# A change to a kernel

A Trainium2 kernel in Tile for eight cores. Each change is traced through the code before it is run; then its result is given, and at the end why.

## The inputs

From the reference program:

~~~python
kernel_name = 'mk_recurrent_d2_jaxref_r8_4d415b'
~~~

The reference program's inputs, by name, type and shape, before any split over the cores:

~~~text
L0_attn_x: bfloat16 [4, 512, 128]
L0_attn_global_token: bfloat16 [1, 1, 128]
L0_attn_qkv_w: bfloat16 [384, 128]
L0_attn_proj_w: bfloat16 [128, 128]
L0_attn_proj_b: bfloat16 [128]
L0_ffn_router_weight: bfloat16 [8, 128]
L0_ffn_router_bias: bfloat16 [8]
L0_ffn_gate_up_proj: bfloat16 [8, 128, 512]
L0_ffn_gate_up_bias: bfloat16 [8, 512]
L0_ffn_down_proj: bfloat16 [8, 256, 128]
L0_ffn_down_bias: bfloat16 [8, 128]
L1_attn_w_qkv: bfloat16 [3072, 128]
L1_attn_w_out: bfloat16 [128, 1024]
L1_attn_rel_bias: bfloat16 [255, 16]
L1_ffn_router_W: bfloat16 [128, 15]
L1_ffn_router_b: bfloat16 [15]
L1_ffn_sW1: bfloat16 [128, 128]
L1_ffn_sb1: bfloat16 [128]
L1_ffn_sW2: bfloat16 [128, 128]
L1_ffn_sb2: bfloat16 [128]
L1_ffn_eW1: bfloat16 [15, 128, 128]
L1_ffn_eb1: bfloat16 [15, 128]
L1_ffn_eW2: bfloat16 [15, 128, 128]
L1_ffn_eb2: bfloat16 [15, 128]
~~~

## The kernel

This version passes the check below. Parts that the changes do not touch are left out, as marked.

~~~python
import numpy as np
import ml_dtypes
from concourse import bass, mybir
F32 = mybir.dt.float32
F16 = mybir.dt.float16
BF16 = mybir.dt.bfloat16
AF = mybir.ActivationFunctionType
ALU = mybir.AluOpType
AX = mybir.AxisListType
MASK = -30000.0
GROUPS = [list(range(8))]
SILU7 = float(7.0 * 1.702 / (1.0 + np.exp(-7.0 * 1.702)))
def input_shard_spec():
    return {"L0_attn_x": (("core_a", "core_b"), None, None)}
def _consts():
    c = {}
    c["i16"] = np.eye(128, dtype=np.float16)
    j = np.zeros((128, 128), np.float16)
    for r in range(64):
        j[r, 63 - r] = 1.0
        j[64 + r, 64 + 63 - r] = 1.0
    bm = np.zeros((128, 16), np.float16)
# ... lines 23 to 29 left out
    bmpad = np.zeros((128, 4, 16), np.float16)
# ... lines 31 to 41 left out
    ka, qb = kaq[:, :, 0:513], kaq[:, :, 513:770]
# ... lines 43 to 47 left out
        ka[par, 4, 0] = MASK
# ... lines 49 to 64 left out
def kernel(tc, ins, outs):
    nc = tc.nc
    out = outs[0]
    C = {k: nc.inline_tensor(v, name="kc_" + k) for k, v in _consts().items()}
    pid = nc.partition_id()
    par = pid % 2
    bat = pid // 2
    import contextlib
    ctx = contextlib.ExitStack()
    with ctx:
        W = ctx.enter_context(tc.tile_pool(name="w", bufs=1))
        A = ctx.enter_context(tc.tile_pool(name="a", bufs=1))
        T = ctx.enter_context(tc.tile_pool(name="t", bufs=3))
        PB = ctx.enter_context(tc.tile_pool(name="pb", bufs=3, space=bass.MemoryType.PSUM))
        PM = ctx.enter_context(tc.tile_pool(name="pm", bufs=2, space=bass.MemoryType.PSUM))
        def pbig(dt=F32):
            return PB.tile([128, 1024], dt, name="big", tag="big")
        def pmm(shape=(128, 512), dt=F32):
            return PM.tile(list(shape), dt, name="mm", tag="mm")
        def th(a):
            return a.tensor if hasattr(a, "tensor") else a
        mm = nc.tensor.matmul
        V = nc.vector
        mhalf = W.tile([128, 4], F32, name="mhalf")
        V.memset(mhalf[:], -0.5)
        ones16 = W.tile([128, 256], F16, name="ones16")
        V.memset(ones16[:], 1.0)
        dummy = W.tile([128, 1], F32, name="dummy")
        nc.scalar.activation(dummy[:], mhalf[:, 0:1], AF.Exp)
        warm = pbig()
        for _ in range(20):
            mm(warm[:, 0:256], lhsT=ones16[:, 0:128], rhs=ones16[:], start=True, stop=True)
        x = ins["L0_attn_x"]
        xn_t = A.tile([128, 4, 128], BF16, name="x_nat")
# ... lines 99 to 101 left out
        def load(name, shape, src, eng=nc.sync, dt=BF16):
            t = W.tile(shape, dt, name=name)
            eng.dma_start(out=t[:], in_=src)
            return t
# ... lines 106 to 108 left out
        ka = kaq[:, 0:513]
        qb = kaq[:, 513:770]
        gT = load("gT", [128, 1], ins["L0_attn_global_token"].rearrange("a b c -> c (a b)"), nc.scalar)
# ... lines 112 to 114 left out
        bm128 = pk[:, 0:16]
        bmpad = pk[:, 16:80].rearrange("p (g m) -> p g m", g=4)
        selm = pk[:, 80:592].rearrange("p (g m) -> p g m", g=4)
        j16 = pk[:, 592:720]
        sel = load("sel", [128, 64], C["sel"][bass.ds(par, 1), :, :].rearrange("a p u -> (a p) u"), nc.gpsimd)
        bv = load("bv", [16, 16, 32], C["bv"].rearrange("p (g m) -> p g m", g=16), nc.scalar, F16)
        pw0 = load("pw0", [128, 128], ins["L0_attn_proj_w"][:, :], nc.scalar)
        gup = W.tile([128, 8, 512], BF16, name="gup")
        gsrc = ins["L0_ffn_gate_up_proj"].rearrange("e h n -> h e n")
        nc.sync.dma_start(out=gup[:, 0:4, 256:512], in_=gsrc[:, 0:4, 256:512])
        gub = W.tile([128, 8, 256], BF16, name="gub")
        nc.gpsimd.memset(gub[:], 0.0)
        gbt = th(ins["L0_ffn_gate_up_bias"])
        nc.sync.dma_start(out=gub[0:1, :, :], in_=bass.AP(gbt, 0, [[4096, 1], [512, 8], [1, 256]]))
        gbu = load("gbu", [16, 128], bass.AP(gbt, 256, [[512, 8], [128, 2], [1, 128]]))
        nc.sync.dma_start(out=gup[:, 4:8, 256:512], in_=gsrc[:, 4:8, 256:512])
        rbias = load("rbias", [128, 2, 16], bass.AP(th(ins["L1_attn_rel_bias"]), 0, [[16, 128], [127 * 16, 2], [1, 16]]))
        nc.sync.dma_start(out=gup[:, 0:4, 0:256], in_=gsrc[:, 0:4, 0:256])
        nc.sync.dma_start(out=gup[:, 4:8, 0:256], in_=gsrc[:, 4:8, 0:256])
        dwn = W.tile([128, 8, 2, 128], BF16, name="dwn")
        dsrc = ins["L0_ffn_down_proj"].rearrange("e (i p) h -> p e i h", p=128)
        for q in range(2):
            nc.sync.dma_start(out=dwn[:, 4 * q : 4 * q + 4, :, :], in_=dsrc[:, 4 * q : 4 * q + 4, :, :])
        dwb = load("dwb", [8, 128], ins["L0_ffn_down_bias"][:, :])
        pb0 = load("pb0", [128, 128], bass.AP(th(ins["L0_attn_proj_b"]), 0, [[0, 128], [1, 128]]))
        w1s = ins["L1_attn_w_qkv"].rearrange("(d w h) c -> d w h c", w=3, h=16)
        w1 = load("w1qk", [64, 2, 16, 128], w1s[:, 0:2, :, :])
        w1v = load("w1v", [64, 16, 128], w1s[:, 2, :, :])
        wo1 = load("wo1", [128, 1024], ins["L1_attn_w_out"][:, :])
        ew1 = W.tile([128, 16, 128], BF16, name="ew1")
        nc.sync.dma_start(out=ew1[:, 0:15, :], in_=ins["L1_ffn_eW1"].rearrange("e d h -> d e h"))
        nc.sync.dma_start(out=ew1[:, 15, :], in_=ins["L1_ffn_sW1"][:, :])
        rw1 = load("rw1", [128, 15], ins["L1_ffn_router_W"][:, :])
        rb1 = load("rb1", [128, 15], bass.AP(th(ins["L1_ffn_router_b"]), 0, [[0, 128], [1, 15]]))
        eb1 = W.tile([16, 128], BF16, name="eb1")
        nc.sync.dma_start(out=eb1[0:15, :], in_=ins["L1_ffn_eb1"][:, :])
        nc.sync.dma_start(out=eb1[15:16, :], in_=ins["L1_ffn_sb1"].rearrange("(a h) -> a h", a=1))
        ew2 = W.tile([128, 16, 128], BF16, name="ew2")
        nc.sync.dma_start(out=ew2[:, 0:15, :], in_=ins["L1_ffn_eW2"].rearrange("e d h -> d e h"))
        nc.sync.dma_start(out=ew2[:, 15, :], in_=ins["L1_ffn_sW2"][:, :])
        eb2 = W.tile([16, 128], BF16, name="eb2")
        nc.sync.dma_start(out=eb2[0:15, :], in_=ins["L1_ffn_eb2"][:, :])
        nc.sync.dma_start(out=eb2[15:16, :], in_=ins["L1_ffn_sb2"].rearrange("(a h) -> a h", a=1))
        wpad = W.tile([128, 2, 16, 32], BF16, name="wpad")
        V.memset(wpad[:], 0.0)
        ibf = W.tile([128, 128], BF16, name="ibf")
        V.tensor_copy(ibf[:], i16[:])
        i32 = W.tile([128, 128], F32, name="i32")
        V.tensor_copy(i32[:], i16[:])
        def lnorm(src, k, dst, nm):
            st = T.tile([128, k, 6], F32, name=nm + "st")
            mv = T.tile([128, k, 2], F32, name=nm + "mv")
            ve = T.tile([128, k], F32, name=nm + "ve")
            rs = T.tile([128, k], F32, name=nm + "rs")
# ... lines 169 to 173 left out
            nb = T.tile([128, k], F32, name=nm + "nb")
            V.scalar_tensor_tensor(nb[:], mv[:, :, 0], -1.0, rs[:], ALU.mult, ALU.mult)
            for i in range(k):
                if i % 2 == 0:
                    V.tensor_scalar(dst[:, i, :], src[:, i, :], mv[:, i, 0:1], rs[:, i : i + 1], ALU.subtract, ALU.mult)
                else:
                    nc.scalar.activation(dst[:, i, :], src[:, i, :], AF.Identity, scale=rs[:, i : i + 1], bias=nb[:, i : i + 1])
            return pw.ins
        xn32 = A.tile([128, 4, 128], F32, name="xn32")
        pow0 = lnorm(xn_t, 4, xn32, "l0")
        wp = pmm((128, 1024), BF16)
        for w in range(3):
            nc.tensor.transpose(wp[:, 128 * w : 128 * w + 128], wqkv0[:, w, :], ibf[:])
        nc.tensor.transpose(wp[:, 384:392], rw0[:], ibf[0:8, 0:8])
        nc.tensor.transpose(wp[:, 392:408], gbu[:], ibf[0:16, 0:16])
        for _ in range(12):
            mm(warm[:, 0:256], lhsT=ones16[:, 0:128], rhs=ones16[:], start=True, stop=True)
        wvk = W.tile([128, 2, 128], BF16, name="wvk")
        nc.scalar.copy(wpad[:, :, :, 0:8], wp[:, 0:256].rearrange("p (w h d) -> p w h d", w=2, h=16))
        nc.scalar.copy(wvk[:].rearrange("p a b -> p (a b)"), wp[:, 128:384])
        rw0t = W.tile([128, 8], F32, name="rw0t")
        nc.scalar.copy(rw0t[:], wp[:, 384:392])
        ubias = W.tile([128, 16], F32, name="ubias")
        V.tensor_scalar(ubias[:], wp[:, 392:408], 1.0, None, ALU.add)
        xT = A.tile([128, 513], F16, name="xT")
        xo32 = A.tile([128, 256], F32, name="xo32")
        xo16 = A.tile([128, 257], F16, name="xo16")
        xtp = pmm()
        for i in range(4):
            nc.tensor.transpose(xtp[:, 128 * i : 128 * i + 128], xn32[:, i, :], i32[:])
        nc.scalar.copy(xT[:, 0:512], xtp[:])
        V.tensor_copy(xT[:, 512:513], gT[:])
        xown = xtp[:].rearrange("c (p h u) -> c p h u", p=4, h=2)[:, :, bass.ds(par, 1), :]
        V.tensor_copy(xo32[:].rearrange("c (p h u) -> c p h u", p=4, h=1), xown)
        V.tensor_copy(xo16[:, 0:256], xo32[:])
        V.tensor_copy(xo16[:, 256:257], xo32[:, 0:1])
        kgp = pmm((128, 1))
        mm(kgp[:], lhsT=wvk[:, 0, :], rhs=gT[:], start=True, stop=True)
        kgbd = T.tile([128, 16], F16, name="kgbd")
        V.tensor_scalar(kgbd[:], bm128, kgp[:, 0:1], None, ALU.mult)
        up_ = pmm((128, 16))
        mm(up_[:], lhsT=wqkv0[:, 0, :], rhs=kgbd[:], start=True, stop=True)
        u0 = T.tile([128, 16], F16, name="u0")
        V.tensor_copy(u0[:], up_[:])
        negm0 = A.tile([128, 257], F16, name="negm0")
        va = A.tile([128, 4, 16, 32], F16, name="va")
        vg = A.tile([128, 16, 32], F16, name="vg")
        pg = A.tile([128, 257], BF16, name="pg")
        ext = W.tile([16, 768], F16, name="ext")
        xm = A.tile([128, 512], F16, name="xm")
        v1 = A.tile([128, 4, 16, 65], F16, name="v1")
        cw1 = A.tile([128, 2, 16], F32, name="cw1")
        with tc.issue_after(pow0):
# ... lines 227 to 229 left out
            nc.gpsimd.memset(va[:, :, :, 8:9], 1.0)
            nc.gpsimd.memset(pg[:], 0.0)
            nc.gpsimd.memset(ext[:], 0.0)
            nc.gpsimd.memset(xm[96:128, :], 1.0)
            nc.gpsimd.memset(v1[:, :, :, 64:65], 1.0)
            nc.gpsimd.memset(cw1[:], 1.0)
        s0p = pmm((16, 257))
        mm(s0p[:], lhsT=u0[:], rhs=xo16[:], start=True, stop=True)
        V.tensor_scalar(negm0[0:16, :], s0p[:], -1.0, 0.0, ALU.mult, ALU.min)
        qT = A.tile([128, 4, 257], F16, name="qT")
        kT = A.tile([128, 4, 513], F16, name="kT")
        def qk(g):
            kp = pbig()
            wk = wpad[:, 1, 4 * g : 4 * g + 4, :].rearrange("p a b -> p (a b)")
            wq = wpad[:, 0, 4 * g : 4 * g + 4, :].rearrange("p a b -> p (a b)")
            mm(kp[:, 0:512], lhsT=wk, rhs=xT[:, 0:512], start=True, stop=True)
            mm(kp[:, 512:513], lhsT=wk, rhs=xT[:, 512:513], start=True, stop=True)
            V.tensor_tensor(kT[:, g, :], kp[:, 0:513], ka, ALU.add)
            qp = pmm((128, 257))
            mm(qp[:], lhsT=wq, rhs=xo16[:], start=True, stop=False)
            mm(qp[:], lhsT=selm[:, g, :], rhs=negm0[:], start=False, stop=True)
            V.tensor_tensor(qT[:, g, :], qp[:], qb, ALU.add)
        def vproj():
            vp = pmm()
            for i in range(4):
                mm(vp[:, 128 * i : 128 * i + 128], lhsT=xT[:, 128 * i : 128 * i + 128], rhs=wvk[:, 1, :], start=True, stop=True)
            V.tensor_copy(va[:, :, :, 0:8], vp[:].rearrange("p (k h d) -> p k h d", k=4, h=16))
            gb = T.tile([128, 16], BF16, name="gb")
            V.tensor_copy(gb[:], gT[:].to_broadcast([128, 16]))
            vgp = pmm((16, 128))
            mm(vgp[:], lhsT=gb[:], rhs=wvk[:, 1, :], start=True, stop=True)
            V.tensor_copy(vg[0:16, :, :], bv[:])
            V.tensor_tensor(vg[0:16, :, 0:8], vgp[:].rearrange("p (h d) -> p h d", h=16), bv[:, :, 0:8], ALU.mult)
        SC = float(8 ** -0.5)
        lg_ = A.tile([128, 4, 16], F16, name="lg_")
        koff = [0, 256, 449, 578]
        kq0 = [1, 64, 128, 192]
        kw = [256, 193, 129, 65]
        def scores(g):
            pt = T.tile([128, 4, 643], BF16, name="PT", bufs=3)
            for rnd in range(2):
                sps = [pbig(), pbig()]
                wid = 449 if rnd == 0 else 194
                for kt in (2 * rnd, 2 * rnd + 1):
                    for j in range(4):
                        o = 512 * (j % 2) + koff[kt] - koff[2 * rnd]
                        mm(
                            sps[j // 2][:, o : o + kw[kt]],
                            lhsT=kT[32 * j : 32 * j + 32, g, 128 * kt : 128 * kt + 128],
                            rhs=qT[32 * j : 32 * j + 32, g, kq0[kt] : 257],
                            start=True,
                            stop=True,
                            tile_position=(32 * j, 0),
                        )
                for b in range(2):
                    nc.scalar.activation(
                        pt[:, 2 * b : 2 * b + 2, koff[2 * rnd] : koff[2 * rnd] + wid],
                        sps[b][:].rearrange("p (j c) -> p j c", j=2)[:, :, 0:wid],
                        AF.Exp,
                        scale=SC,
                    )
            return pt
        osb0 = A.tile([128, 4, 257], F32, name="osb0")
        def pv0(g, pt):
            ot = pmm((128, 257))
            mm(ot[:, 1:257], lhsT=vg[:, 4 * g : 4 * g + 4, :].rearrange("p a b -> p (a b)"), rhs=pg[:, 1:257], start=True, stop=False, skip_group_check=True)
            for kt in range(4):
                for j in range(4):
                    mm(
                        ot[32 * j : 32 * j + 32, kq0[kt] : 257],
                        lhsT=va[:, kt, 4 * g + j, :],
                        rhs=pt[:, j, koff[kt] : koff[kt] + kw[kt]],
                        start=False,
                        stop=(kt == 3),
                        skip_group_check=True,
                        tile_position=(0, 32 * j),
                    )
            V.tensor_copy(osb0[:, g, 1:257], ot[:, 1:257])
        def router(lg_ps, rb, E, k, dst, nm):
            lg = T.tile([128, 2, E], F32, name=nm + "lg")
            V.tensor_tensor(lg[:], lg_ps, rb.unsqueeze(1).to_broadcast([128, 2, E]), ALU.add)
            t8 = T.tile([128, 2, 8], F32, name=nm + "t8")
            ng = T.tile([128, 2], F32, name=nm + "ng")
            ex = T.tile([128, 2, E], F32, name=nm + "ex")
            sm = T.tile([128, 2], F32, name=nm + "sm")
# ... lines 315 to 319 left out
            rc = T.tile([128, 2], F32, name=nm + "rc")
# ... lines 321 to 324 left out
        uall = A.tile([128, 8, 512], F16, name="uall")
        acts = A.tile([128, 8, 512], F16, name="acts")
        def ffn_up(e):
            up = pmm()
            for i in range(2):
                mm(up[:, 256 * i : 256 * i + 256], lhsT=gup[:, e, 256 + 128 * i : 384 + 128 * i], rhs=xo16[:, 0:256], start=True, stop=True)
            for i in range(2):
                V.tensor_scalar(
                    uall[:, e, 256 * i : 256 * i + 256], up[:, 256 * i : 256 * i + 256], ubias[:, 2 * e + i : 2 * e + i + 1], 8.0, ALU.add, ALU.min
                )
            V.tensor_scalar(uall[:, e, :], uall[:, e, :], -6.0, None, ALU.max)
        def lgk(g):
            V.tensor_tensor(lg_[:, g, :], bmpad[:, g, :], kT[:, g, 512:513].to_broadcast([128, 16]), ALU.mult)
        qk(0)
        lg0 = pmm((128, 2, 8))
        for i in range(2):
            mm(lg0[:, i, :], lhsT=xo32[:, 128 * i : 128 * i + 128], rhs=rw0t[:], start=True, stop=True)
        cw0 = A.tile([128, 2, 8], F32, name="cw0")
        router(lg0[:], rb0[:], 8, 2, cw0, "r0")
        qk(1)
        pts = [scores(0)]
        cwt_ps = pmm((16, 256))
        for i in range(2):
            nc.tensor.transpose(cwt_ps[0:8, 128 * i : 128 * i + 128], cw0[:, i, :], i32[:])
        cwT0 = A.tile([8, 256], F16, name="cwT0")
        V.tensor_copy(cwT0[:], cwt_ps[0:8, :])
        cwd0 = nc.dram_tensor("cwd0", [8, 256], F16)
        nc.gpsimd.dma_start(out=cwd0[:, :], in_=cwT0[:])
        cwb0 = A.tile([128, 8, 256], F16, name="cwb0")
        nc.gpsimd.dma_start(out=cwb0[:], in_=bass.AP(cwd0[:, :].tensor, 0, [[0, 128], [256, 8], [1, 256]]))
        qk(2)
        pts.append(scores(1))
        qk(3)
        def ffn_ucw(e):
            uv = uall[:, e, :].rearrange("p (i n) -> p i n", i=2)
            eng = nc.gpsimd if e < 5 else V
            eng.tensor_tensor(uv, uv, cwb0[:, e : e + 1, :].to_broadcast([128, 2, 256]), ALU.mult)
        rbp = pmm((16, 256), BF16)
        nc.tensor.transpose(rbp[:, 0:128], rbias[:, 0, :], ibf[:])
        nc.tensor.transpose(rbp[:, 128:256], rbias[:, 1, :], ibf[:])
        rbl = W.tile([16, 1], F32, name="rbl")
        V.tensor_copy(rbl[:], rbp[:, 255:256])
        V.tensor_scalar(ext[:, 1:128], rbp[:, 0:127], rbl[:, 0:1], None, ALU.subtract)
        V.tensor_scalar(ext[:, 128:256], rbp[:, 128:256], rbl[:, 0:1], None, ALU.subtract)
        extd = nc.dram_tensor("extd", [16, 768], F16)
        nc.sync.dma_start(out=extd[:, :], in_=ext[:])
        bT = W.tile([128, 16, 256], F16, name="bT")
        et = extd[:, :].tensor
        nc.sync.dma_start(out=bT[0:64, :, :], in_=bass.AP(et, 1 + 192 - 64 * par, [[1, 64], [768, 16], [1, 256]]))
        nc.sync.dma_start(out=bT[64:128, :, :], in_=bass.AP(et, 1 + 64 - 64 * par, [[1, 64], [768, 16], [1, 256]]))
        nc.gpsimd.memset(bT[:, :, 0:1], 0.0)
        c0b = W.tile([16, 256], F16, name="c0b")
        V.tensor_copy(c0b[:], ext[:, bass.ds(448 * par, 256)])
        V.memset(c0b[:, 0:1], 0.0)
        c0tp = pmm((128, 2, 16), F16)
        for k in range(2):
            nc.tensor.transpose(c0tp[:, k, :], c0b[:, 128 * k : 128 * k + 128], i16[0:16, 0:16])
        c0T = W.tile([128, 2, 16], F16, name="c0T")
        V.tensor_copy(c0T[:], c0tp[:])
        gbp = pmm((128, 16), BF16)
        nc.tensor.transpose(gbp[:], eb1[:], ibf[0:16, 0:16])
        ebias = W.tile([128, 16], F32, name="ebias")
        V.tensor_copy(ebias[:], gbp[:])
        pwt = pmm((128, 128), BF16)
        nc.tensor.transpose(pwt[:], pw0[:], ibf[:])
        pwT = W.tile([128, 128], BF16, name="pwT")
        V.tensor_copy(pwT[:], pwt[:])
        xop = pmm((128, 2, 128))
        for p in range(4):
            mm(xop[64 * (p % 2) : 64 * (p % 2) + 64, p // 2, :], lhsT=sel[:], rhs=xn_t[:, p, :], start=True, stop=True)
        xo = A.tile([128, 2, 128], F32, name="xo")
        V.tensor_copy(xo[:], xop[:])
        for g in range(4):
            lgk(g)
        vproj()
        sgp = pmm((16, 257))
        for g in range(4):
            mm(sgp[:], lhsT=lg_[:, g, :], rhs=qT[:, g, :], start=(g == 0), stop=(g == 3))
        nc.scalar.activation(pg[0:16, 1:257], sgp[:, 1:257], AF.Exp, scale=SC)
        pts.append(scores(2))
        ffn_up(0)
        ffn_up(1)
        pv0(0, pts[0])
        ffn_up(2)
        pts.append(scores(3))
        for e in range(3):
            ffn_ucw(e)
        pv0(1, pts[1])
        ffn_up(3)
        ffn_up(4)
        w1k = W.tile([64, 16, 128], F16, name="w1k")
        nc.gpsimd.tensor_tensor(w1k[:], w1[:, 1, :, :], w1[:, 1, :, 127:128].to_broadcast([64, 16, 128]), ALU.subtract)
        ffn_ucw(3)
        ffn_ucw(4)
        wvp = pmm((128, 1024), BF16)
        for h in range(16):
            nc.tensor.transpose(wvp[:, 64 * h : 64 * h + 64], w1v[:, h, :], ibf[0:64, 0:64])
        wvT = W.tile([128, 1024], BF16, name="wvT")
        V.tensor_copy(wvT[:], wvp[:])
        wop = pmm((128, 1024), BF16)
        for k in range(8):
            nc.tensor.transpose(wop[:, 128 * k : 128 * k + 128], wo1[:, 128 * k : 128 * k + 128], ibf[:])
        woT = W.tile([128, 1024], BF16, name="woT")
        V.tensor_copy(woT[:], wop[:])
        pv0(2, pts[2])
        for e in range(5, 8):
            ffn_up(e)
        pv0(3, pts[3])
        for e in range(5, 8):
            ffn_ucw(e)
        def gate(e):
            gp = pbig()
            for ee in range(2):
                for i in range(2):
                    go = gp[:, 512 * ee + 256 * i : 512 * ee + 256 * i + 256]
                    mm(go, lhsT=gup[:, e + ee, 128 * i : 128 * i + 128], rhs=xo16[:, 0:256], start=True, stop=False)
                    mm(go, lhsT=gub[:, e + ee, 128 * i : 128 * i + 128], rhs=ones16[:, 0:256], start=False, stop=True)
            z = T.tile([128, 1024], F16, name="z", bufs=2)
            nc.scalar.activation(z[:], gp[:], AF.Silu, scale=1.702)
            V.tensor_scalar(z[:], z[:], SILU7, 1.0 / 1.702, ALU.min, ALU.mult)
            V.tensor_tensor(
                acts[:, e : e + 2, :].rearrange("p a b -> p (a b)"), z[:], uall[:, e : e + 2, :].rearrange("p a b -> p (a b)"), ALU.mult
            )
        def down(e):
            for i in range(2):
                for ee in range(2):
                    for k in range(2):
                        mm(
                            facc[:, 512 * i : 512 * i + 128],
                            lhsT=acts[:, e + ee, 256 * k + 128 * i : 256 * k + 128 * i + 128],
                            rhs=dwn[:, e + ee, k, :],
                            start=False,
                            stop=(e + ee == 7 and k == 1),
                            skip_group_check=True,
                        )
        gate(0)
        gate(2)
        facc = pbig()
        for i in range(2):
            mm(facc[:, 512 * i : 512 * i + 128], lhsT=cwT0[:, 128 * i : 128 * i + 128], rhs=dwb[:], start=True, stop=False, skip_group_check=True)
        down(0)
        gate(4)
        down(2)
        gate(6)
        down(4)
        down(6)
        mh = W.tile([128, 16, 128], F16, name="mh")
        for q in range(2):
            mp = pbig()
            for k in range(8):
                h = 8 * q + k
                mm(mp[:, 128 * k : 128 * k + 128], lhsT=w1[:, 0, h, :], rhs=w1k[:, h, :], start=True, stop=True)
            nc.scalar.activation(mh[:, 8 * q : 8 * q + 8, :].rearrange("p a b -> p (a b)"), mp[:], AF.Copy, scale=0.125)
        g0 = A.tile([128, 2, 128], F32, name="g0")
        nc.scalar.activation(g0[:], facc[:].rearrange("p (a b) -> p a b", a=2)[:, :, 0:128], AF.Silu)
        nc.scalar.activation(dummy[:], g0[:, 0, 0:1], AF.Exp, scale=0.0)
        V.tensor_copy(osb0[:, :, 0:1], osb0[:, :, 256:257])
        o0 = A.tile([128, 2, 128], F16, name="o0")
        for t in range(2):
            tp = pmm((128, 4, 128))
            for g in range(4):
                nc.tensor.transpose(tp[:, g, :], osb0[:, g, 128 * t : 128 * t + 128], i32[:])
            tv = tp[:].rearrange("p g (j e) -> p (g j) e", j=4)
            rc0 = T.tile([128, 16, 1], F32, name="rc0")
# ... lines 489 to 493 left out
        o0T = A.tile([128, 256], F16, name="o0T")
# ... lines 495 to 499 left out
        x1 = A.tile([128, 2, 128], F32, name="x1")
        V.tensor_tensor(x1[:], sp0[:], g0[:], ALU.mult)
        V.tensor_tensor(x1[:], x1[:], xo[:], ALU.add)
        xn1 = A.tile([128, 2, 128], F16, name="xn1")
        lnorm(x1, 2, xn1, "l1")
        x1tp = pmm((128, 256), F16)
        for t in range(2):
            nc.tensor.transpose(x1tp[:, 128 * t : 128 * t + 128], xn1[:, t, :], i16[:])
        x1T = A.tile([128, 256], F16, name="x1T")
        V.tensor_copy(x1T[:], x1tp[:])
        ev1 = A.tile([128, 8, 256], F16, name="ev1")
        with tc.collective(replica_groups=GROUPS, shared_outs=[ev1[:]], sems=1) as cc:
            (recv,) = cc.sems
            cc.remote_dma_broadcast_einops(ev1[:], x1T[:], remote_sem=recv, repeat="R p f -> S p R f")
            cc.wait_inc(recv, 16, acquire=[ev1[:]])
        xf = A.tile([128, 512], F16, name="xf")
        def spread():
            for dst, n in ((xm, 127), (xf, 128)):
                for h in range(2):
                    V.tensor_copy(
                        dst[0:n, :].rearrange("c (p h u) -> c h p u", p=4, h=2)[:, h : h + 1, :, :],
                        ev1[0:n, bass.ds(2 * bat + h, 1), :].rearrange("c h (p u) -> c h p u", p=4),
                    )
        G = []
        def gproj(q):
            gt = A.tile([128, 4, 256], F16, name=f"G{q}")
            gp = pbig()
            for k in range(4):
                mm(gp[:, 256 * k : 256 * k + 256], lhsT=mh[:, 4 * q + k, :], rhs=x1T[:], start=True, stop=True)
            if q % 2 == 0:
                nc.scalar.copy(gt[:].rearrange("p a b -> p (a b)"), gp[:])
            else:
                V.tensor_copy(gt[:].rearrange("p a b -> p (a b)"), gp[:])
            G.append(gt)
        hs = uall[:].rearrange("p e (a b) -> p (e a) b", a=2)
        def ffn1_up(e):
            hp = pbig()
            for k in range(4):
                mm(hp[:, 256 * k : 256 * k + 256], lhsT=ew1[:, e + k, :], rhs=x1T[:], start=True, stop=True)
            for k in range(4):
                nc.scalar.activation(hs[:, e + k, :], hp[:, 256 * k : 256 * k + 256], AF.Relu, bias=ebias[:, e + k : e + k + 1])
        def ffn1_cw(e):
            n = min(4, 15 - e)
            nc.gpsimd.tensor_tensor(hs[:, e : e + n, :], hs[:, e : e + n, :], cwb1[:, e : e + n, :], ALU.mult)
        g1 = A.tile([128, 2, 128], F32, name="g1")
        def ffn1_down():
            fa = pmm((128, 2, 128))
            for i in range(2):
                mm(fa[:, i, :], lhsT=cwT1[:, 128 * i : 128 * i + 128], rhs=eb2[:], start=True, stop=False)
                for e in range(16):
                    mm(fa[:, i, :], lhsT=hs[:, e, 128 * i : 128 * i + 128], rhs=ew2[:, e, :], start=False, stop=(e == 15))
            tnh = T.tile([128, 2, 128], F32, name="tnh", bufs=1)
            nc.scalar.activation(tnh[:], fa[:], AF.Tanh, scale=0.5)
            V.scalar_tensor_tensor(g1[:], tnh[:], 1.0, fa[:], ALU.add, ALU.mult)
        def vproj1(kt):
            vp = pbig()
            for k in range(2):
                mm(vp[:, 512 * k : 512 * k + 512], lhsT=xf[:, 128 * kt : 128 * kt + 128], rhs=wvT[:, 512 * k : 512 * k + 512], start=True, stop=True)
            nc.scalar.copy(v1[:, kt, :, 0:64], vp[:].rearrange("p (h d) -> p h d", h=16))
        nms = {}
        def pass1(c, t):
            if t == 0:
                nms[c] = T.tile([128, 2, 2], F16, name="nm")
            nm = nms[c]
            sp = pbig()
            for k in range(2):
                h = 2 * c + k
                so = sp[:, 512 * k : 512 * k + 512]
                mm(so, lhsT=G[h // 4][:, h % 4, 128 * t : 128 * t + 128], rhs=xm[:], start=True, stop=True)
                if t == 1:
                    mm(so[:, 0:256], lhsT=j16, rhs=bT[:, h, :], start=False, stop=True, skip_group_check=True)
            V.tensor_reduce(nm[:, t, :], sp[:].rearrange("p (k c) -> p k c", k=2), AX.X, ALU.max, negate=True)
        def maxima(c):
            nm = nms[c]
            V.tensor_copy(nm[0:1, 0, :], c0m[:, 2 * c : 2 * c + 2])
            nmp = pmm((2, 256), F16)
            for t in range(2):
                nc.tensor.transpose(nmp[:, 128 * t : 128 * t + 128], nm[:, t, :], i16[:])
            nmT = T.tile([2, 256], F16, name="nmT")
            V.tensor_copy(nmT[:], nmp[:])
            nc.sync.dma_start(out=G[c // 2][127:128, 2 * (c % 2) : 2 * (c % 2) + 2, :], in_=nmT[:])
        def c0max():
            cp = pmm((16, 512))
            gc = T.tile([128, 16], F16, name="gc", bufs=1)
            for q in range(4):
                V.tensor_copy(gc[:, 4 * q : 4 * q + 4], G[q][:, :, 0])
            mm(cp[:], lhsT=gc[:], rhs=xm[:], start=True, stop=True)
            mm(cp[:, 0:256], lhsT=i16[0:16, 0:16], rhs=c0b[:], start=False, stop=True, skip_group_check=True)
            cm = T.tile([16, 1], F16, name="cm", bufs=1)
            V.tensor_reduce(cm[:], cp[:], AX.X, ALU.max, negate=True)
            ct = pmm((1, 16), F16)
            nc.tensor.transpose(ct[:], cm[:], i16[0:16, 0:16])
            V.tensor_copy(c0m[:], ct[:])
        c0m = W.tile([1, 16], F16, name="c0m")
        ptl = {}
        def pass2(c, k):
# ... lines 596 to 604 left out
            pt = T.tile([128, 4, 256], F16, name="pt", bufs=4)
            nc.scalar.activation(pt[:].rearrange("p a b -> p (a b)"), sp[:], AF.Exp)
            ptl[h] = pt
        oT = A.tile([128, 8, 256], F16, name="oT")
        def pv1(c):
# ... lines 610 to 615 left out
            rc = T.tile([128, 4, 1], F32, name="rc1")
            opv = ops[:].rearrange("p t k d -> p (t k) d")
            V.reciprocal(rc[:], opv[:, :, 64:65])
            osb = T.tile([128, 4, 64], F16, name="osb")
# ... lines 620 to 641 left out
        cwT1 = A.tile([16, 256], F16, name="cwT1")
        nc.scalar.copy(cwT1[:], cwt1_ps[:])
        cwd1 = nc.dram_tensor("cwd1", [16, 256], F16)
        nc.sync.dma_start(out=cwd1[:, :], in_=cwT1[:])
        cwb1 = A.tile([128, 15, 256], F16, name="cwb1")
# ... lines 647 to 673 left out
        ob = A.tile([128, 2, 128], BF16, name="ob")
        for t in range(2):
            xo2 = T.tile([128, 128], F32, name="xo2", bufs=2)
            V.scalar_tensor_tensor(xo2[:], s1p[:, t, :], 0.5, g1[:, t, :], ALU.mult, ALU.mult)
            V.tensor_tensor(ob[:, t, :], xo2[:], x1[:, t, :], ALU.add)
        ev2 = [A.tile([128, 8, 128], BF16, name=f"ev2{t}") for t in range(2)]
# ... lines 680 to 685 left out
        BS = 512 * 128
# ... lines 687 to 700 left out
~~~

## The check

Each version is built for the chip and then run in the instruction-level simulator with its race detector on. The run must end, and the outputs must be finite and agree with the reference within bounds. A version can fail by a data race, a semaphore race, a deadlock, NaN or inf, wrong values, a read of memory that it has not written, or a refusal by the build. The simulator fills memory that was never written with NaN and refuses most reads of bytes that still belong to an earlier tile. Tile gives a tile its slot at its first write; tiles of one tag take their slots in the order in which the code first writes them, while other ready work may be reordered; a deadlock over slots is found when the kernel is built.

## Change 1, to the kernel above

~~~diff
--- before.py
+++ after.py
@@ -75,12 +75,14 @@
         W = ctx.enter_context(tc.tile_pool(name="w", bufs=1))
         A = ctx.enter_context(tc.tile_pool(name="a", bufs=1))
         T = ctx.enter_context(tc.tile_pool(name="t", bufs=3))
-        PB = ctx.enter_context(tc.tile_pool(name="pb", bufs=3, space=bass.MemoryType.PSUM))
-        PM = ctx.enter_context(tc.tile_pool(name="pm", bufs=2, space=bass.MemoryType.PSUM))
+        c0x = contextlib.ExitStack()
+        PB0 = c0x.enter_context(tc.tile_pool(name="pb0", bufs=2, space=bass.MemoryType.PSUM))
+        PM0 = c0x.enter_context(tc.tile_pool(name="pm0", bufs=4, space=bass.MemoryType.PSUM))
+        psum = [PB0, PM0]
         def pbig(dt=F32):
-            return PB.tile([128, 1024], dt, name="big", tag="big")
+            return psum[0].tile([128, 1024], dt, name="big", tag="big")
         def pmm(shape=(128, 512), dt=F32):
-            return PM.tile(list(shape), dt, name="mm", tag="mm")
+            return psum[1].tile(list(shape), dt, name="mm", tag="mm")
         def th(a):
             return a.tensor if hasattr(a, "tensor") else a
         mm = nc.tensor.matmul
@@ -122,12 +124,12 @@
         gup = W.tile([128, 8, 512], BF16, name="gup")
         gsrc = ins["L0_ffn_gate_up_proj"].rearrange("e h n -> h e n")
         nc.sync.dma_start(out=gup[:, 0:4, 256:512], in_=gsrc[:, 0:4, 256:512])
+        gbt = th(ins["L0_ffn_gate_up_bias"])
+        gbu = load("gbu", [16, 128], bass.AP(gbt, 256, [[512, 8], [128, 2], [1, 128]]))
+        nc.sync.dma_start(out=gup[:, 4:8, 256:512], in_=gsrc[:, 4:8, 256:512])
         gub = W.tile([128, 8, 256], BF16, name="gub")
         nc.gpsimd.memset(gub[:], 0.0)
-        gbt = th(ins["L0_ffn_gate_up_bias"])
         nc.sync.dma_start(out=gub[0:1, :, :], in_=bass.AP(gbt, 0, [[4096, 1], [512, 8], [1, 256]]))
-        gbu = load("gbu", [16, 128], bass.AP(gbt, 256, [[512, 8], [128, 2], [1, 128]]))
-        nc.sync.dma_start(out=gup[:, 4:8, 256:512], in_=gsrc[:, 4:8, 256:512])
         rbias = load("rbias", [128, 2, 16], bass.AP(th(ins["L1_attn_rel_bias"]), 0, [[16, 128], [127 * 16, 2], [1, 16]]))
         nc.sync.dma_start(out=gup[:, 0:4, 0:256], in_=gsrc[:, 0:4, 0:256])
         nc.sync.dma_start(out=gup[:, 4:8, 0:256], in_=gsrc[:, 4:8, 0:256])
@@ -141,20 +143,6 @@
         w1 = load("w1qk", [64, 2, 16, 128], w1s[:, 0:2, :, :])
         w1v = load("w1v", [64, 16, 128], w1s[:, 2, :, :])
         wo1 = load("wo1", [128, 1024], ins["L1_attn_w_out"][:, :])
-        ew1 = W.tile([128, 16, 128], BF16, name="ew1")
-        nc.sync.dma_start(out=ew1[:, 0:15, :], in_=ins["L1_ffn_eW1"].rearrange("e d h -> d e h"))
-        nc.sync.dma_start(out=ew1[:, 15, :], in_=ins["L1_ffn_sW1"][:, :])
-        rw1 = load("rw1", [128, 15], ins["L1_ffn_router_W"][:, :])
-        rb1 = load("rb1", [128, 15], bass.AP(th(ins["L1_ffn_router_b"]), 0, [[0, 128], [1, 15]]))
-        eb1 = W.tile([16, 128], BF16, name="eb1")
-        nc.sync.dma_start(out=eb1[0:15, :], in_=ins["L1_ffn_eb1"][:, :])
-        nc.sync.dma_start(out=eb1[15:16, :], in_=ins["L1_ffn_sb1"].rearrange("(a h) -> a h", a=1))
-        ew2 = W.tile([128, 16, 128], BF16, name="ew2")
-        nc.sync.dma_start(out=ew2[:, 0:15, :], in_=ins["L1_ffn_eW2"].rearrange("e d h -> d e h"))
-        nc.sync.dma_start(out=ew2[:, 15, :], in_=ins["L1_ffn_sW2"][:, :])
-        eb2 = W.tile([16, 128], BF16, name="eb2")
-        nc.sync.dma_start(out=eb2[0:15, :], in_=ins["L1_ffn_eb2"][:, :])
-        nc.sync.dma_start(out=eb2[15:16, :], in_=ins["L1_ffn_sb2"].rearrange("(a h) -> a h", a=1))
         wpad = W.tile([128, 2, 16, 32], BF16, name="wpad")
         V.memset(wpad[:], 0.0)
         ibf = W.tile([128, 128], BF16, name="ibf")
@@ -185,7 +173,6 @@
         for w in range(3):
             nc.tensor.transpose(wp[:, 128 * w : 128 * w + 128], wqkv0[:, w, :], ibf[:])
         nc.tensor.transpose(wp[:, 384:392], rw0[:], ibf[0:8, 0:8])
-        nc.tensor.transpose(wp[:, 392:408], gbu[:], ibf[0:16, 0:16])
         for _ in range(12):
             mm(warm[:, 0:256], lhsT=ones16[:, 0:128], rhs=ones16[:], start=True, stop=True)
         wvk = W.tile([128, 2, 128], BF16, name="wvk")
@@ -193,16 +180,13 @@
         nc.scalar.copy(wvk[:].rearrange("p a b -> p (a b)"), wp[:, 128:384])
         rw0t = W.tile([128, 8], F32, name="rw0t")
         nc.scalar.copy(rw0t[:], wp[:, 384:392])
-        ubias = W.tile([128, 16], F32, name="ubias")
-        V.tensor_scalar(ubias[:], wp[:, 392:408], 1.0, None, ALU.add)
-        xT = A.tile([128, 513], F16, name="xT")
+        xT = A.tile([128, 512], F16, name="xT")
         xo32 = A.tile([128, 256], F32, name="xo32")
         xo16 = A.tile([128, 257], F16, name="xo16")
         xtp = pmm()
         for i in range(4):
             nc.tensor.transpose(xtp[:, 128 * i : 128 * i + 128], xn32[:, i, :], i32[:])
-        nc.scalar.copy(xT[:, 0:512], xtp[:])
-        V.tensor_copy(xT[:, 512:513], gT[:])
+        nc.scalar.copy(xT[:], xtp[:])
         xown = xtp[:].rearrange("c (p h u) -> c p h u", p=4, h=2)[:, :, bass.ds(par, 1), :]
         V.tensor_copy(xo32[:].rearrange("c (p h u) -> c p h u", p=4, h=1), xown)
         V.tensor_copy(xo16[:, 0:256], xo32[:])
@@ -237,18 +221,27 @@
         mm(s0p[:], lhsT=u0[:], rhs=xo16[:], start=True, stop=True)
         V.tensor_scalar(negm0[0:16, :], s0p[:], -1.0, 0.0, ALU.mult, ALU.min)
         qT = A.tile([128, 4, 257], F16, name="qT")
-        kT = A.tile([128, 4, 513], F16, name="kT")
+        kT = A.tile([128, 4, 512], F16, name="kT")
+        def wk(g):
+            return wpad[:, 1, 4 * g : 4 * g + 4, :].rearrange("p a b -> p (a b)")
+        def wq(g):
+            return wpad[:, 0, 4 * g : 4 * g + 4, :].rearrange("p a b -> p (a b)")
         def qk(g):
-            kp = pbig()
-            wk = wpad[:, 1, 4 * g : 4 * g + 4, :].rearrange("p a b -> p (a b)")
-            wq = wpad[:, 0, 4 * g : 4 * g + 4, :].rearrange("p a b -> p (a b)")
-            mm(kp[:, 0:512], lhsT=wk, rhs=xT[:, 0:512], start=True, stop=True)
-            mm(kp[:, 512:513], lhsT=wk, rhs=xT[:, 512:513], start=True, stop=True)
-            V.tensor_tensor(kT[:, g, :], kp[:, 0:513], ka, ALU.add)
+            kp = pmm()
+            mm(kp[:], lhsT=wk(g), rhs=xT[:], start=True, stop=True)
+            V.tensor_tensor(kT[:, g, :], kp[:], ka[:, 0:512], ALU.add)
             qp = pmm((128, 257))
-            mm(qp[:], lhsT=wq, rhs=xo16[:], start=True, stop=False)
+            mm(qp[:], lhsT=wq(g), rhs=xo16[:], start=True, stop=False)
             mm(qp[:], lhsT=selm[:, g, :], rhs=negm0[:], start=False, stop=True)
             V.tensor_tensor(qT[:, g, :], qp[:], qb, ALU.add)
+        lg_ = A.tile([128, 4, 16], F16, name="lg_")
+        def kglobal():
+            kc = pmm((128, 4, 1))
+            for g in range(4):
+                mm(kc[:, g, :], lhsT=wk(g), rhs=gT[:], start=True, stop=True)
+            kgs = T.tile([128, 4, 1], F16, name="kgs")
+            V.tensor_tensor(kgs[:], kc[:], ka[:, 512:513].unsqueeze(1).to_broadcast([128, 4, 1]), ALU.add)
+            V.tensor_tensor(lg_[:], bmpad, kgs[:].to_broadcast([128, 4, 16]), ALU.mult)
         def vproj():
             vp = pmm()
             for i in range(4):
@@ -261,30 +254,29 @@
             V.tensor_copy(vg[0:16, :, :], bv[:])
             V.tensor_tensor(vg[0:16, :, 0:8], vgp[:].rearrange("p (h d) -> p h d", h=16), bv[:, :, 0:8], ALU.mult)
         SC = float(8 ** -0.5)
-        lg_ = A.tile([128, 4, 16], F16, name="lg_")
         koff = [0, 256, 449, 578]
         kq0 = [1, 64, 128, 192]
         kw = [256, 193, 129, 65]
         def scores(g):
             pt = T.tile([128, 4, 643], BF16, name="PT", bufs=3)
             for rnd in range(2):
-                sps = [pbig(), pbig()]
                 wid = 449 if rnd == 0 else 194
-                for kt in (2 * rnd, 2 * rnd + 1):
-                    for j in range(4):
-                        o = 512 * (j % 2) + koff[kt] - koff[2 * rnd]
-                        mm(
-                            sps[j // 2][:, o : o + kw[kt]],
-                            lhsT=kT[32 * j : 32 * j + 32, g, 128 * kt : 128 * kt + 128],
-                            rhs=qT[32 * j : 32 * j + 32, g, kq0[kt] : 257],
-                            start=True,
-                            stop=True,
-                            tile_position=(32 * j, 0),
-                        )
                 for b in range(2):
+                    sp = pbig()
+                    for kt in (2 * rnd, 2 * rnd + 1):
+                        for j in (2 * b, 2 * b + 1):
+                            o = 512 * (j % 2) + koff[kt] - koff[2 * rnd]
+                            mm(
+                                sp[:, o : o + kw[kt]],
+                                lhsT=kT[32 * j : 32 * j + 32, g, 128 * kt : 128 * kt + 128],
+                                rhs=qT[32 * j : 32 * j + 32, g, kq0[kt] : 257],
+                                start=True,
+                                stop=True,
+                                tile_position=(32 * j, 0),
+                            )
                     nc.scalar.activation(
                         pt[:, 2 * b : 2 * b + 2, koff[2 * rnd] : koff[2 * rnd] + wid],
-                        sps[b][:].rearrange("p (j c) -> p j c", j=2)[:, :, 0:wid],
+                        sp[:].rearrange("p (j c) -> p j c", j=2)[:, :, 0:wid],
                         AF.Exp,
                         scale=SC,
                     )
@@ -333,8 +325,10 @@
                     uall[:, e, 256 * i : 256 * i + 256], up[:, 256 * i : 256 * i + 256], ubias[:, 2 * e + i : 2 * e + i + 1], 8.0, ALU.add, ALU.min
                 )
             V.tensor_scalar(uall[:, e, :], uall[:, e, :], -6.0, None, ALU.max)
-        def lgk(g):
-            V.tensor_tensor(lg_[:, g, :], bmpad[:, g, :], kT[:, g, 512:513].to_broadcast([128, 16]), ALU.mult)
+        def ffn_ucw(e):
+            uv = uall[:, e, :].rearrange("p (i n) -> p i n", i=2)
+            eng = nc.gpsimd if e < 6 else V
+            eng.tensor_tensor(uv, uv, cwb0[:, e : e + 1, :].to_broadcast([128, 2, 256]), ALU.mult)
         qk(0)
         lg0 = pmm((128, 2, 8))
         for i in range(2):
@@ -349,16 +343,44 @@
         cwT0 = A.tile([8, 256], F16, name="cwT0")
         V.tensor_copy(cwT0[:], cwt_ps[0:8, :])
         cwd0 = nc.dram_tensor("cwd0", [8, 256], F16)
-        nc.gpsimd.dma_start(out=cwd0[:, :], in_=cwT0[:])
+        nc.sync.dma_start(out=cwd0[:, :], in_=cwT0[:])
         cwb0 = A.tile([128, 8, 256], F16, name="cwb0")
-        nc.gpsimd.dma_start(out=cwb0[:], in_=bass.AP(cwd0[:, :].tensor, 0, [[0, 128], [256, 8], [1, 256]]))
+        cwd = nc.sync.dma_start(out=cwb0[:], in_=bass.AP(cwd0[:, :].tensor, 0, [[0, 128], [256, 8], [1, 256]]))
+        with tc.issue_after(cwd.ins):
+            ew1 = W.tile([128, 16, 128], BF16, name="ew1")
+            nc.sync.dma_start(out=ew1[:, 0:15, :], in_=ins["L1_ffn_eW1"].rearrange("e d h -> d e h"))
+            nc.sync.dma_start(out=ew1[:, 15, :], in_=ins["L1_ffn_sW1"][:, :])
+            rw1 = load("rw1", [128, 15], ins["L1_ffn_router_W"][:, :])
+            rb1 = load("rb1", [128, 15], bass.AP(th(ins["L1_ffn_router_b"]), 0, [[0, 128], [1, 15]]))
+            eb1 = W.tile([16, 128], BF16, name="eb1")
+            nc.sync.dma_start(out=eb1[0:15, :], in_=ins["L1_ffn_eb1"][:, :])
+            nc.sync.dma_start(out=eb1[15:16, :], in_=ins["L1_ffn_sb1"].rearrange("(a h) -> a h", a=1))
+            ew2 = W.tile([128, 16, 128], BF16, name="ew2")
+            nc.sync.dma_start(out=ew2[:, 0:15, :], in_=ins["L1_ffn_eW2"].rearrange("e d h -> d e h"))
+            nc.sync.dma_start(out=ew2[:, 15, :], in_=ins["L1_ffn_sW2"][:, :])
+            eb2 = W.tile([16, 128], BF16, name="eb2")
+            nc.sync.dma_start(out=eb2[0:15, :], in_=ins["L1_ffn_eb2"][:, :])
+            nc.sync.dma_start(out=eb2[15:16, :], in_=ins["L1_ffn_sb2"].rearrange("(a h) -> a h", a=1))
+        gbp = pmm((128, 32), BF16)
+        nc.tensor.transpose(gbp[:, 0:16], gbu[:], ibf[0:16, 0:16])
+        ubias = W.tile([128, 16], F32, name="ubias")
+        V.tensor_scalar(ubias[:], gbp[:, 0:16], 1.0, None, ALU.add)
         qk(2)
         pts.append(scores(1))
+        kglobal()
         qk(3)
-        def ffn_ucw(e):
-            uv = uall[:, e, :].rearrange("p (i n) -> p i n", i=2)
-            eng = nc.gpsimd if e < 5 else V
-            eng.tensor_tensor(uv, uv, cwb0[:, e : e + 1, :].to_broadcast([128, 2, 256]), ALU.mult)
+        vproj()
+        sgp = pmm((16, 257))
+        for g in range(4):
+            mm(sgp[:], lhsT=lg_[:, g, :], rhs=qT[:, g, :], start=(g == 0), stop=(g == 3))
+        nc.scalar.activation(pg[0:16, 1:257], sgp[:, 1:257], AF.Exp, scale=SC)
+        pts.append(scores(2))
+        ffn_up(0)
+        ffn_up(1)
+        pv0(0, pts[0])
+        pts.append(scores(3))
+        ffn_up(2)
+        pv0(1, pts[1])
         rbp = pmm((16, 256), BF16)
         nc.tensor.transpose(rbp[:, 0:128], rbias[:, 0, :], ibf[:])
         nc.tensor.transpose(rbp[:, 128:256], rbias[:, 1, :], ibf[:])
@@ -381,10 +403,19 @@
             nc.tensor.transpose(c0tp[:, k, :], c0b[:, 128 * k : 128 * k + 128], i16[0:16, 0:16])
         c0T = W.tile([128, 2, 16], F16, name="c0T")
         V.tensor_copy(c0T[:], c0tp[:])
-        gbp = pmm((128, 16), BF16)
-        nc.tensor.transpose(gbp[:], eb1[:], ibf[0:16, 0:16])
-        ebias = W.tile([128, 16], F32, name="ebias")
-        V.tensor_copy(ebias[:], gbp[:])
+        w1k = W.tile([64, 16, 128], F16, name="w1k")
+        nc.gpsimd.tensor_tensor(w1k[:], w1[:, 1, :, :], w1[:, 1, :, 127:128].to_broadcast([64, 16, 128]), ALU.subtract)
+        for e in range(4):
+            ffn_ucw(e)
+        ffn_up(3)
+        ffn_up(4)
+        pv0(2, pts[2])
+        ffn_up(5)
+        pv0(3, pts[3])
+        ffn_up(6)
+        ffn_up(7)
+        for e in range(4, 8):
+            ffn_ucw(e)
         pwt = pmm((128, 128), BF16)
         nc.tensor.transpose(pwt[:], pw0[:], ibf[:])
         pwT = W.tile([128, 128], BF16, name="pwT")
@@ -394,44 +425,6 @@
             mm(xop[64 * (p % 2) : 64 * (p % 2) + 64, p // 2, :], lhsT=sel[:], rhs=xn_t[:, p, :], start=True, stop=True)
         xo = A.tile([128, 2, 128], F32, name="xo")
         V.tensor_copy(xo[:], xop[:])
-        for g in range(4):
-            lgk(g)
-        vproj()
-        sgp = pmm((16, 257))
-        for g in range(4):
-            mm(sgp[:], lhsT=lg_[:, g, :], rhs=qT[:, g, :], start=(g == 0), stop=(g == 3))
-        nc.scalar.activation(pg[0:16, 1:257], sgp[:, 1:257], AF.Exp, scale=SC)
-        pts.append(scores(2))
-        ffn_up(0)
-        ffn_up(1)
-        pv0(0, pts[0])
-        ffn_up(2)
-        pts.append(scores(3))
-        for e in range(3):
-            ffn_ucw(e)
-        pv0(1, pts[1])
-        ffn_up(3)
-        ffn_up(4)
-        w1k = W.tile([64, 16, 128], F16, name="w1k")
-        nc.gpsimd.tensor_tensor(w1k[:], w1[:, 1, :, :], w1[:, 1, :, 127:128].to_broadcast([64, 16, 128]), ALU.subtract)
-        ffn_ucw(3)
-        ffn_ucw(4)
-        wvp = pmm((128, 1024), BF16)
-        for h in range(16):
-            nc.tensor.transpose(wvp[:, 64 * h : 64 * h + 64], w1v[:, h, :], ibf[0:64, 0:64])
-        wvT = W.tile([128, 1024], BF16, name="wvT")
-        V.tensor_copy(wvT[:], wvp[:])
-        wop = pmm((128, 1024), BF16)
-        for k in range(8):
-            nc.tensor.transpose(wop[:, 128 * k : 128 * k + 128], wo1[:, 128 * k : 128 * k + 128], ibf[:])
-        woT = W.tile([128, 1024], BF16, name="woT")
-        V.tensor_copy(woT[:], wop[:])
-        pv0(2, pts[2])
-        for e in range(5, 8):
-            ffn_up(e)
-        pv0(3, pts[3])
-        for e in range(5, 8):
-            ffn_ucw(e)
         def gate(e):
             gp = pbig()
             for ee in range(2):
@@ -450,7 +443,7 @@
                 for ee in range(2):
                     for k in range(2):
                         mm(
-                            facc[:, 512 * i : 512 * i + 128],
+                            facc[i][:],
                             lhsT=acts[:, e + ee, 256 * k + 128 * i : 256 * k + 128 * i + 128],
                             rhs=dwn[:, e + ee, k, :],
                             start=False,
@@ -459,15 +452,25 @@
                         )
         gate(0)
         gate(2)
-        facc = pbig()
+        facc = [pmm((128, 128)) for _ in range(2)]
         for i in range(2):
-            mm(facc[:, 512 * i : 512 * i + 128], lhsT=cwT0[:, 128 * i : 128 * i + 128], rhs=dwb[:], start=True, stop=False, skip_group_check=True)
+            mm(facc[i][:], lhsT=cwT0[:, 128 * i : 128 * i + 128], rhs=dwb[:], start=True, stop=False, skip_group_check=True)
         down(0)
         gate(4)
         down(2)
         gate(6)
         down(4)
         down(6)
+        wvp = pmm((128, 1024), BF16)
+        for h in range(16):
+            nc.tensor.transpose(wvp[:, 64 * h : 64 * h + 64], w1v[:, h, :], ibf[0:64, 0:64])
+        wvT = W.tile([128, 1024], BF16, name="wvT")
+        V.tensor_copy(wvT[:], wvp[:])
+        wop = pmm((128, 1024), BF16)
+        for k in range(8):
+            nc.tensor.transpose(wop[:, 128 * k : 128 * k + 128], wo1[:, 128 * k : 128 * k + 128], ibf[:])
+        woT = W.tile([128, 1024], BF16, name="woT")
+        V.tensor_copy(woT[:], wop[:])
         mh = W.tile([128, 16, 128], F16, name="mh")
         for q in range(2):
             mp = pbig()
@@ -476,7 +479,8 @@
                 mm(mp[:, 128 * k : 128 * k + 128], lhsT=w1[:, 0, h, :], rhs=w1k[:, h, :], start=True, stop=True)
             nc.scalar.activation(mh[:, 8 * q : 8 * q + 8, :].rearrange("p a b -> p (a b)"), mp[:], AF.Copy, scale=0.125)
         g0 = A.tile([128, 2, 128], F32, name="g0")
-        nc.scalar.activation(g0[:], facc[:].rearrange("p (a b) -> p a b", a=2)[:, :, 0:128], AF.Silu)
+        for i in range(2):
+            nc.scalar.activation(g0[:, i, :], facc[i][:], AF.Silu)
         nc.scalar.activation(dummy[:], g0[:, 0, 0:1], AF.Exp, scale=0.0)
         V.tensor_copy(osb0[:, :, 0:1], osb0[:, :, 256:257])
         o0 = A.tile([128, 2, 128], F16, name="o0")
@@ -507,6 +511,9 @@
             nc.tensor.transpose(x1tp[:, 128 * t : 128 * t + 128], xn1[:, t, :], i16[:])
         x1T = A.tile([128, 256], F16, name="x1T")
         V.tensor_copy(x1T[:], x1tp[:])
+        c0x.close()
+        psum[0] = ctx.enter_context(tc.tile_pool(name="pb", bufs=3, space=bass.MemoryType.PSUM))
+        psum[1] = ctx.enter_context(tc.tile_pool(name="pm", bufs=2, space=bass.MemoryType.PSUM))
         ev1 = A.tile([128, 8, 256], F16, name="ev1")
         with tc.collective(replica_groups=GROUPS, shared_outs=[ev1[:]], sems=1) as cc:
             (recv,) = cc.sems
@@ -520,6 +527,10 @@
                         dst[0:n, :].rearrange("c (p h u) -> c h p u", p=4, h=2)[:, h : h + 1, :, :],
                         ev1[0:n, bass.ds(2 * bat + h, 1), :].rearrange("c h (p u) -> c h p u", p=4),
                     )
+        gbp = pmm((128, 16), BF16)
+        nc.tensor.transpose(gbp[:], eb1[:], ibf[0:16, 0:16])
+        ebias = W.tile([128, 16], F32, name="ebias")
+        V.tensor_copy(ebias[:], gbp[:])
         G = []
         def gproj(q):
             gt = A.tile([128, 4, 256], F16, name=f"G{q}")
~~~

### Trace

1. The diff, hunk by hunk.
 - Pools: `PB0` (bufs=2, tag `big`) and `PM0` (bufs=4, tag `mm`) on a separate `c0x`, reached through `psum`.
 - Loads: the `gub` memset and its row DMA move after `gbu`; the `ew1` to `eb2` loads move later.
 - The `gbu` transpose and `ubias` leave `wp`; `xT` shrinks from 513 to 512 columns.
 - `kT` shrinks to 512; `qk` uses `pmm`; `kglobal` replaces `lgk`.
 - `scores` takes one `pbig` per `b`, not a pair.
 - `ffn_ucw` moves up, with GpSimd for `e < 6`.
 - The `cwd0` and `cwb0` DMAs move to `nc.sync`; the late loads follow under `issue_after`; a new `gbp` gives `ubias`.
 - `kglobal`, `vproj`, `sgp`, `scores(2)`, `scores(3)`, `ffn_up`, `pv0`, `ffn_ucw`, `w1k`, `wvp` and `wop` are reordered.
 - `facc` becomes two `pmm` tiles; `g0` is read from them one at a time.
 - `c0x.close()`, then pools `pb` (3) and `pm` (2); `ebias` is made there.

2. PSUM space. A `big` tile is 1024 × 4 = 4096 bytes, two banks; an `mm` tile is at most 2048 bytes, one bank, `wp` being 1024 × 2 = 2048. The first phase needs 2·2 + 4·1 = 8 banks and the second 3·2 + 2·1 = 8. The Trainium skill's PSUM page gives 8 banks of 2 KiB per partition. Both phases fit, provided that the first pair has gone when the second opens; `c0x.close()` stands between them, and the two closed pools are the newest ones in PSUM.

3. Does any printed line touch a first-phase PSUM tile after the close? `x1tp` is read by `V.tensor_copy(x1T[:], x1tp[:])` just before it. `sp0` is read at `x1`, `facc` at `g0`; `warm` is last written in the 12-trip loop. Later PSUM tiles come from `pbig()` and `pmm()`, which look up `psum` at call time. The printed lines hold no stale use.

4. `qk` and `kglobal`. `kp[:]` is [128, 512] fp32, one bank, and `ka[:, 0:512]` matches it. Scores read `kT` up to 128·3 + 128 = 512. The dropped column 512 went only to `lgk`. Now `kc[:, g, :]` for g = 0..3 takes four single-column matmuls, each with `start=True`. Does the fourth start damage column 0? The start clears bits and not data, and no column accumulates, so all four survive. `kgs` is [128, 4, 1] and broadcasts against `bmpad` [128, 4, 16]. `wpad` was filled from `wp` and `gT` was loaded. VectorE has one PSUM input, `kc`. This is the same arithmetic, with `gT` read directly.

5. `scores`. Round 0, b=0: j=0 writes columns 0..255 and 256..448, and j=1 writes 512..767 and 768..960. The read takes `[:, :, 0:449]` of each half, all written. Round 1: 129 + 65 = 194 columns, again all written. Can two row tiles meet in a bank? j even stays in the first bank and j odd in the second, so not within a tile. The next user of a slot waits for the release after the Exp. With two slots, each tile needs only its own Exp, so no cycle arises.

6. `PT` has bufs=3. `scores(3)` is the fourth `PT` tile and needs the slot of `pts[0]`; `pv0(0, pts[0])` is written before it. `pv0(0)` needs `vg` and `pg`, made by `vproj()` and the `sgp` Exp, which now stand earlier. No deadlock appears there.

7. SP queue. `cwd0` is written and then read into `cwb0`; that RAW on the DRAM tensor is what Tile's access history covers, and a DMA completion semaphore gives the order, as the queue alone does not. The late loads wait behind `cwd` and feed nothing that `cwT0` needs. `gbu` is loaded before, so the transpose into `gbp[:, 0:16]` and `ubias` precede `ffn_up(0)`. `eb1` is loaded before the second `gbp`. The first fifteen rows of `ew1` and its last come from separate DMAs, as before.

8. `facc`. Two tiles in two banks, each with one `start=True` from `dwb` and then `start=False` from `down(0)` to `down(6)`. They hold two of four `mm` slots while `wvp` and `wop` take one each. `g0` reads each whole [128, 128]. The close is clean.

9. The `ffn` order is counted next, since `uall` is written by one helper and rewritten by another. `ffn_up(e)` writes `uall[:, e, :]`: two `V.tensor_scalar` halves out of PSUM, then the max with -6. `ffn_ucw(e)` reads and writes the same slice: `eng.tensor_tensor(uv, uv, cwb0[...], ALU.mult)`. In the new order the calls run:
 - `ffn_up(0)`, `ffn_up(1)`, `pv0(0)`, `scores(3)`, `ffn_up(2)`, `pv0(1)`;
 - the bias block and `w1k`;
 - `for e in range(4): ffn_ucw(e)`;
 - `ffn_up(3)`, `ffn_up(4)`, `pv0(2)`, `ffn_up(5)`, `pv0(3)`, `ffn_up(6)`, `ffn_up(7)`;
 - `for e in range(4, 8): ffn_ucw(e)`.

10. Does every multiplication follow its slice's writer? Trip e=0: written by `ffn_up(0)`, yes. Trips e=1 and e=2: yes. Trip e=3: `range(4)` includes 3, and the only call `ffn_up(3)` stands on the next line after the loop. Second loop, e=4..7: `ffn_up(4)` to `ffn_up(7)` all precede, yes. So only e=3 is out of place. The old code ran `range(3)` there, and `ffn_ucw(3)` after `ffn_up(3)`.

11. Might something else have written `uall[:, 3, :]`, 512 F16 columns at 1536..2047 of the tile? `uall` is one `A` tile with bufs=1. No memset names it; the GpSimd memsets shown cover `va`, `pg`, `ext`, `xm`, `v1` and `cw1`, and lines 227 to 229 inside that block are left out, but `uall` is created only after it. `hs` aliases `uall` and is written in layer 1 alone. Before `ffn_ucw(3)` the written columns are 0..1535.

12. Could scheduling put `ffn_up(3)` first? Tile records dependencies in the traced order: the multiply traced first is a read and a write of the slice, and the later `ffn_up(3)` is a WAR and WAW successor that must wait. Every schedule therefore runs the GpSimd multiply on unwritten bytes. The simulator fills those with NaN, so the operand is NaN. Afterwards `ffn_up(3)` overwrites it with finite values, and expert 3 would miss its routing weight; `gate(2)` would use it unweighted.

13. Weighing. The fault in step 10 is certain on every schedule: the read of `uall[:, 3, :]` before any write. It is met before the wrong values downstream. The forecast is a failure on a read of never-written memory; the same event might be reported as NaN on the way, and if the read were tolerated, the missing weight of expert 3 would give wrong values.

Verdict before the run: it reads memory that it has not written, or goes out of bounds (chance of passing: 3 in 100).

### Result

The version read memory that it had not written, or went out of bounds.

~~~text
concourse.bass_interp.WorkerFailure: Worker process crashed during simulation: 1 (exit code 1), 2 (exit code 1), 3 (exit code 1), 4 (exit code 1), 5 (exit code 1), 6 (exit code 1), 7 (exit code 1), 8 (exit code 1)
Worker 1 raised RuntimeError: Attempt to read data for sbuf tensor uall_285 (id: 58) accessed memory that's uninitialized
(The other workers' errors are in this exception's `raised`, and on stderr.)
~~~

## Trying a fix

Steps 10 to 12 found this fault. The message's uninitialized sbuf tensor `uall_285` is `uall`; its slice 3 is multiplied in `for e in range(4):` before `ffn_up(3)`. The repair must put that multiply after its writer; the second loop already stands there.

~~~diff
--- before.py
+++ after.py
@@ -406,5 +406,5 @@
         w1k = W.tile([64, 16, 128], F16, name="w1k")
         nc.gpsimd.tensor_tensor(w1k[:], w1[:, 1, :, :], w1[:, 1, :, 127:128].to_broadcast([64, 16, 128]), ALU.subtract)
-        for e in range(4):
+        for e in range(3):
             ffn_ucw(e)
         ffn_up(3)
@@ -415,5 +415,5 @@
         ffn_up(6)
         ffn_up(7)
-        for e in range(4, 8):
+        for e in range(3, 8):
             ffn_ucw(e)
         pwt = pmm((128, 128), BF16)
~~~

The loops now multiply slices 0 to 2 after `ffn_up(2)` and slices 3 to 7 after `ffn_up(7)`, each once and before `gate`. No tile or PSUM slot is added. The remaining risk is a fault that the early stop hid, in `kglobal`, in the pools opened after `c0x.close()`, or in left-out lines. The printed uses of these agree in shape, and 8 banks are used in each phase, so a pass is likely. Chance of passing: 88 in 100.

The patched version passed the check.

The run confirms that the order of the slice-3 calls was the fault that stopped the check; the patched version was not run on a chip. The patch cures it: `ffn_ucw(3)` now follows its writer. It gives up the early multiply of slice 3, which now stands in the traced order behind `ffn_up(7)`. Moving `ffn_up(3)` above the first loop is another place to mend. No other hunk was tested alone.

## Why change 1 failed

Tile takes dependencies in traced order, so a multiply written ahead of its slice's writer stays ahead of it on every schedule. Before the change the early loop was `range(3)`, and `ffn_ucw(3)` stood after `ffn_up(3)`.

A chip would be harmed (not run): `ffn_up(3)` overwrites the early product, so `gate(2)` and `down(2)` use expert 3 without its weight, and the output would be wrong.

The trace in hindsight. Right forecast, right cause. Steps 10 to 12 decided it and hold. Step 13 left open whether the event would be reported as NaN; the message settles that it is refused as an uninitialized read. The patched version changes the two loop bounds alone, so the pool switch, the `scores` slots, `kglobal`, the `facc` tiles and the late loads, closed in steps 2 to 8, passed together in the simulator. Step 11 noted the left-out lines 227 to 229 but did not rest on them, since `uall` is created after them. Its list of the GpSimd memsets shown leaves out those of `gub` and `bT`; neither writes `uall`, so its conclusion stands. The trace named no second fault.

To carry over. When calls of a producing helper and an in-place updating helper are reordered or a loop bound changes, list for every index which call comes first in the code; Tile keeps that order, even when it puts the update before the write.
